# A change to a kernel

A Trainium2 kernel in raw Bass. Each change is traced through the code before it is run; then its result is given, and at the end why.

## The inputs

From the reference program:

~~~python
kernel_name = 'mk_hybrid_d4_jaxref_r8_b51f23'
~~~

The reference program's inputs, by name, type and shape:

~~~text
L0_attn_a_x: float32 [4, 1024, 128]
L0_attn_a_rms_w: float32 [128]
L0_attn_a_in_W: float32 [128, 512]
L0_attn_a_in_b: float32 [512]
L0_attn_a_conv_w: float32 [256, 4]
L0_attn_a_conv_b: float32 [256]
L0_attn_a_A_log: float32 [256, 16]
L0_attn_a_dbc_W: float32 [256, 48]
L0_attn_a_dbc_b: float32 [48]
L0_attn_a_dup_W: float32 [16, 256]
L0_attn_a_dup_b: float32 [256]
L0_attn_a_out_W: float32 [256, 128]
L0_attn_a_out_b: float32 [128]
L0_attn_b_W_attn: float32 [128, 384]
L0_attn_b_W_proj: float32 [128, 128]
L0_ffn_w_up: float32 [512, 128]
L0_ffn_w_down: float32 [128, 512]
L1_attn_a_wq: float32 [128, 128]
L1_attn_a_bq: float32 [128]
L1_attn_a_wk: float32 [128, 128]
L1_attn_a_bk: float32 [128]
L1_attn_a_wv: float32 [128, 128]
L1_attn_a_bv: float32 [128]
L1_attn_a_wo: float32 [128, 128]
L1_attn_a_bo: float32 [128]
L1_attn_b_Wq: float32 [128, 128]
L1_attn_b_bq: float32 [128]
L1_attn_b_Wk: float32 [128, 128]
L1_attn_b_bk: float32 [128]
L1_attn_b_Wv: float32 [128, 128]
L1_attn_b_bv: float32 [128]
L1_attn_b_Wo: float32 [128, 128]
L1_attn_b_bo: float32 [128]
L1_ffn_router_w: float32 [8, 128]
L1_ffn_expert_fc: float32 [8, 128, 512]
L1_ffn_expert_proj: float32 [8, 128, 512]
L2_attn_a_attn_W: float32 [128, 384]
L2_attn_a_attn_b: float32 [384]
L2_attn_a_out_W: float32 [128, 128]
L2_attn_a_out_b: float32 [128]
L2_attn_b_in_proj_w: float32 [800, 128]
L2_attn_b_conv_w: float32 [512, 4]
L2_attn_b_conv_b: float32 [512]
L2_attn_b_dt_bias: float32 [32]
L2_attn_b_A_log: float32 [32]
L2_attn_b_ln_w: float32 [256]
L2_attn_b_out_proj_w: float32 [128, 256]
L2_ffn_W1: float32 [512, 128]
L2_ffn_b1: float32 [512]
L2_ffn_W2: float32 [128, 512]
L2_ffn_b2: float32 [128]
L3_attn_a_Win: float32 [128, 128]
L3_attn_a_b_in: float32 [128]
L3_attn_a_Wg: float32 [128, 128]
L3_attn_a_bg: float32 [128]
L3_attn_a_Wout: float32 [128, 128]
L3_attn_a_bout: float32 [128]
L3_attn_a_convw: float32 [128, 3]
L3_attn_a_convb: float32 [128]
L3_attn_a_A: float32 [128, 16]
L3_attn_a_Wb: float32 [128, 16]
L3_attn_a_bb: float32 [16]
L3_attn_a_Wc: float32 [128, 16]
L3_attn_a_bc: float32 [16]
L3_attn_a_Wdt: float32 [128, 128]
L3_attn_a_bdt: float32 [128]
L3_attn_b_Wq: float32 [128, 64]
L3_attn_b_Wk: float32 [128, 16]
L3_attn_b_Wv: float32 [128, 32]
L3_attn_b_Wp: float32 [128, 128]
L3_attn_b_bp: float32 [128]
L3_ffn_w1_w: float32 [512, 128]
L3_ffn_w1_s: float32 [512]
L3_ffn_w2_w: float32 [512, 128]
L3_ffn_w2_s: float32 [512]
L3_ffn_h1_w: float32 [512, 512]
L3_ffn_h1_s: float32 [512]
L3_ffn_h2_w: float32 [512, 512]
L3_ffn_h2_s: float32 [512]
L3_ffn_w3_w: float32 [128, 512]
L3_ffn_w3_s: float32 [128]
~~~

## The kernel

This version passes the check below. Parts that the changes do not touch are left out, as marked.

~~~python
from contextlib import ExitStack, contextmanager
import numpy as np
import concourse.bass as bass
from concourse import mybir
ALU = mybir.AluOpType
ACT = mybir.ActivationFunctionType
AX = mybir.AxisListType
F32 = mybir.dt.float32
BF16 = mybir.dt.bfloat16
ds = bass.ds
LAYERS = list(range(16))
P = 128
B, S, D = 4, 1024, 128
T = B * S
NT = 512
TILES = T // NT
# ... lines 17 to 21 left out
def stage(nc, tag):
    with ExitStack() as ctx:
        sems = []
        def sb(name, shape, dt=F32):
            return ctx.enter_context(nc.sbuf_tensor(f"{tag}_{name}", shape, dt))
        def ps(name, shape):
            return ctx.enter_context(nc.psum_tensor(f"{tag}_ps_{name}", shape, F32))
        def sem(name):
            s = nc.alloc_semaphore(f"{tag}_{name}")
            sems.append(s)
            return s
# ... lines 33 to 35 left out
class Net:
    def __init__(self, nc, ctx, dram):
        self.nc, self.dram = nc, dram
        sb = lambda n, s, d=F32: ctx.enter_context(nc.sbuf_tensor(n, s, d))
        self.x = sb("x_res", [P, T])
        self.xn = sb("x_norm", [P, T])
        self.ident = sb("ident", [P, P])
        self.center = sb("center", [P, P])
        self.ones = sb("ones_over_1", [P, P])
        self.mean = sb("ones_over_d", [P, P])
        self.identb = sb("ident_bf16", [P, P], BF16)
        self.cols = sb("const_cols", [P, 8])
        self.ln_eps = self.cols[:, 0:1]
        self.rms_eps = self.cols[:, 1:2]
        self.one = self.cols[:, 2:3]
        self.zero = self.cols[:, 3:4]
        self.rms_floor = self.cols[:, 4:5]
def load_consts(net):
    nc = net.nc
    with stage(nc, "init") as (sb, ps, sem):
        loaded, made = sem("loaded"), sem("made")
        with nc.Block() as block:
            @block.sync
            def _(sp):
                sp.dma_start(net.x[:, :], net.dram["x"]).then_inc(loaded, 16)
                sp.dma_start(net.ident[:, :], net.dram["ident"]).then_inc(loaded, 16)
                sp.wait_ge(loaded, 32)
            @block.vector
            def _(dve):
                for j, v in enumerate((LN_EPS, RMS_EPS, 1.0, 0.0, RMS_FLOOR)):
                    nc.vector.memset(net.cols[:, j:j + 1], v)
                nc.vector.memset(net.ones[:, :], 1.0)
                nc.vector.memset(net.mean[:, :], 1.0 / D)
                dve.wait_ge(loaded, 32)
                nc.vector.tensor_scalar(net.center[:, :], net.ident[:, :], -1.0 / D, None, ALU.add)
                nc.vector.tensor_copy(net.identb[:, :], net.ident[:, :])
def store_out(net, out):
    nc = net.nc
    with stage(nc, "fin") as (sb, ps, sem):
        stored = sem("stored")
        with nc.Block() as block:
            @block.sync
            def _(sp):
                sp.dma_start(out, net.x[:, :]).then_inc(stored, 16)
                sp.wait_ge(stored, 16)
# ... lines 81 to 162 stand in the diff
    NW = P * FC * P
    with stage(nc, tag) as (sb, ps, sem):
        if rms_in:
            fac = sb("rms_factor", [P, T])
            layer_norm(net, tag + "_ln", ("div", RMS_FLOOR, fac))
        else:
            layer_norm(net, tag + "_ln")
        w = [sb("w_up", [P, FC * P]), sb("w_down", [P, FC * P])]
        wt = [sb("q_up", [P, FC * P]), sb("q_down", [P, FC * P])]
        neg = sb("below", [P, FC * P])
        absum = sb("abs_sum", [P, 2])
        thr = sb("threshold", [P, 4])
        bias = sb("biases", [P, 8])
        g = sb("hidden", [P, 2, FC, NT])
        gsq = sb("hidden_sq", [P, FC, NT])
        ssum = sb("sum_sq", [P, NT])
        y = sb("down", [P, T])
        msq = sb("mean_sq", [P, T]) if rms_in else None
        pw = ps("weight_sum", [P, NT])
        ph = ps("up", [P, 2, 2, NT])
        py = ps("down_acc", [P, 2, NT])
        pm = ps("ms_acc", [P, NT])
        w_in, abs_ready, wsum_ready, w_ready, chain = (sem(n) for n in (
            "weights_in", "abs_ready", "wsum_ready", "w_ready", "chain"))
        x_ready, up_ready, gelu_done, g_free = (sem(n) for n in (
            "x_ready", "up_ready", "gelu_done", "g_free"))
        ss_ready, dn_ready, dn_free, tail_a, tail_b = (sem(n) for n in (
            "ss_ready", "dn_ready", "dn_free", "tail_act", "tail_dve"))
        with nc.Block() as block:
            @block.sync
            def _(sp):
                sp.dma_start(w[0][:, :], net.dram[wup]).then_inc(w_in, 16)
                sp.dma_start(w[1][:, :].rearrange("p (k d) -> p k d", k=FC),
                             net.dram[wdn].rearrange("(k p) d -> p k d", p=P)).then_inc(w_in, 16)
                if b1:
                    sp.dma_start(bias[:, 0:4], net.dram[b1]).then_inc(w_in, 16)
                    sp.dma_start(bias[:, 4:5], net.dram[b2]).then_inc(w_in, 16)
            def down(pe, i, p):
                pe.wait_ge(gelu_done, 4 * i + 2 * p + 4)
                pe.wait_ge(dn_free, 2 * i + p + 1)
                for k in range(FC):
# ... lines 204 to 210 left out
            def _(pe):
# ... lines 212 to 214 left out
                with pe.Fori(0, TILES // 2) as i:
                    for p in range(2):
                        if rms_in:
                            pe.wait_ge(x_ready, 2 * i + p + 1)
                        for half in range(2):
                            pe.wait_ge(gelu_done, 4 * i + 2 * p + half + 1)
                            for c in range(2):
                                k = 2 * half + c
                                mm = nc.tensor.matmul(ph[:, half, c, :], wt[0][:, k * P:(k + 1) * P],
                                                      xn[:, ds((2 * i + p) * NT, NT)], start=True, stop=True)
# ... lines 225 to 229 left out
            def _(act):
                act.sem_inc(gelu_done, 2)
                with act.Fori(0, TILES // 2) as i:
                    for p in range(2):
                        act.wait_ge(g_free, 2 * i + p + 1)
                        for half in range(2):
                            act.wait_ge(up_ready, 4 * i + 2 * p + half + 1)
                            if b1:
                                for c in range(2):
                                    k = 2 * half + c
                                    a = nc.scalar.activation(g[:, p, k, :], ph[:, half, c, :],
                                                             ACT.Gelu, bias=bias[:, k:k + 1])
# ... lines 242 to 244 left out
                if rms_in:
                    nc.scalar.preload_act_table_set("natural_log_exp_and_others")
                    steps = ((ACT.Ln, {}), (ACT.Exp, dict(scale=0.5)), (ACT.Ln, dict(bias=net.rms_floor)),
                             (ACT.Exp, dict(scale=-1.0)))
                    for k, (func, more) in enumerate(steps):
                        for q in range(4):
                            if k == 0:
                                act.wait_ge(x_ready, TILES + 4 * (q + 1))
# ... lines 253 to 257 left out
            def _(dve):
                dve.wait_ge(w_in, 64 if b1 else 32)
                for m in range(2):
                    last = nc.vector.tensor_reduce(absum[:, m:m + 1], w[m][:, :], AX.X, ALU.add,
                                                   apply_absolute_value=True)
                last.then_inc(abs_ready, 1)
# ... lines 264 to 271 left out
                for m in range(2):
# ... lines 273 to 282 left out
                    nc.vector.tensor_tensor(wt[m][:, :], w[m][:, :], wt[m][:, :], ALU.add).then_inc(chain, 1)
# ... lines 284 to 288 left out
                if rms_in:
                    with dve.Fori(0, TILES) as i:
                        tok = ds(i * NT, NT)
                        nc.vector.tensor_tensor(xn[:, tok], xn[:, tok], fac[:, tok], ALU.mult).then_inc(x_ready, 1)
                with dve.Fori(0, TILES // 2) as i:
                    for p in range(2):
                        tok = ds((2 * i + p) * NT, NT)
                        if rms_in:
# ... lines 297 to 300 left out
                            nc.vector.tensor_tensor(gsq[:, 0:2, :], gsq[:, 0:2, :], gsq[:, 2:4, :], ALU.add).then_inc(chain, 1)
                            dve.wait_ge(chain, c0 + 2)
                            nc.vector.tensor_tensor(ssum[:, :], gsq[:, 0, :], gsq[:, 1, :], ALU.add).then_inc(chain, 1)
# ... lines 304 to 309 left out
                            dve.wait_ge(x_ready, TILES + (2 * i + p) * 2 + 2)
                        else:
                            dve.wait_ge(dn_ready, 2 * i + p + 1)
                            nc.vector.scalar_tensor_tensor(x[:, tok], py[:, p, :], bias[:, 4:5], x[:, tok],
                                                           ALU.add, ALU.add).then_inc(x_ready, 1)
# ... lines 315 to 317 left out
                if rms_in:
# ... lines 319 to 322 left out
                    for q in range(4):
                        part = slice(q * 2 * NT, (q + 1) * 2 * NT)
                        dve.wait_ge(tail_b, q + 1)
                        nc.vector.tensor_tensor(x[:, part], x[:, part], y[:, part], ALU.add)
HEADS = 16
# ... lines 328 to 330 left out
AHEAD = 24
TURN_COST = 1200
DECAY_SPAN = 384
def attention(net, tag, w, dq, scale, rope=False, alibi=False, decay=False, bias=False, out_bias=False):
    nc, x, xn, dram = net.nc, net.x, net.xn, net.dram
    R = HEADS * dq
# ... lines 337 to 343 left out
    with ExitStack() as ctx:
# ... lines 345 to 347 left out
        attn_project(net, tag, w, dq, rope, bias, decay, parts, v, qs, ks)
        attn_core(net, tag, w, dq, r0, scale, alibi, decay, parts, v, qs, ks, heads_out, sums)
    attn_output(net, tag, w, out_bias, heads_out, sums, rsums)
def attn_project(net, tag, w, dq, rope, bias, decay, parts, v, qs, ks):
    nc, xn, dram = net.nc, net.xn, net.dram
    R = HEADS * dq
    with stage(nc, tag + "_proj") as (sb, ps, sem):
# ... lines 355 to 368 left out
        with nc.Block() as block:
            @block.sync
            def _(sp):
                for j, n in enumerate(("wq", "wk", "wq_sw", "wk_sw")[:NW]):
                    sp.dma_start(ws[j][:, :], dram[w[n]]).then_inc(w_in, 16)
                    n_in[0] += 16
                    if bias:
                        sp.dma_start(bcol[0:R, j:j + 1], dram[w["b" + n[1:]]]).then_inc(w_in, 16)
# ... lines 377 to 379 left out
                if bias:
# ... lines 381 to 385 left out
                for b in range(B):
# ... lines 387 to 389 left out
                    for j, n in enumerate("qk"):
                        for slot in range(6):
                            sp.dma_start(parts[n].rearrange("(b h s d) t -> b s h d t", b=B, s=6, d=dq)[b, slot],
                                         part[0:R, j, PAIRS[slot][j], b * S:(b + 1) * S]).then_inc(stored, 16)
                sp.wait_ge(stored, 16 * 12 * B)
            @block.tensor
            def _(pe):
                pe.wait_ge(w_in, n_in[0])
                with pe.Fori(0, TILES) as i:
                    for j in range(2):
                        pe.wait_ge(mm_free, 2 * i + j + 1)
                        for m in range(j, NW, 2):
                            mm = nc.tensor.matmul(pq[:, m, :], ws[m][:, :], xn[:, ds(i * NT, NT)],
                                                  start=True, stop=True)
                        mm.then_inc(mm_ready, 1)
                for m in range(T // P):
                    if m % 4 == 0 and m >= 8:
                        pe.wait_ge(v_free, m // 4 - 1)
                    mm = nc.tensor.matmul(pv[:, m // 4 % 2, m % 4 * P:(m % 4 + 1) * P],
                                          xn[:, m * P:(m + 1) * P], wv[:, :], start=True, stop=True)
# ... lines 410 to 412 left out
            def _(dve):
# ... lines 414 to 418 left out
                with dve.Fori(0, B) as b:
                    for h in range(2):
                        for j in range(2):
# ... lines 422 to 424 left out
                            if rope:
                                nc.vector.scalar_tensor_tensor(t1[0:R, j, h, :], pq[0:R, j, :], bcol[0:R, j:j + 1],
                                                               tab[0:R, 0, h * NT:(h + 1) * NT], ALU.add, ALU.mult)
                                nc.vector.scalar_tensor_tensor(t2[0:R, j, h, :], pq[0:R, 2 + j, :], bcol[0:R, 2 + j:3 + j],
                                                               tab[0:R, 1, h * NT:(h + 1) * NT], ALU.add, ALU.mult
                                                               ).then_inc(made, 1)
                                dve.wait_ge(made, n + 1)
                                nc.vector.tensor_tensor(t1[0:R, j, h, :], t1[0:R, j, h, :], t2[0:R, j, h, :],
                                                        ALU.add).then_inc(val, 1)
                            elif bias:
                                nc.vector.tensor_scalar(t1[0:R, j, h, :], pq[0:R, j, :], bcol[0:R, j:j + 1], None,
                                                        ALU.add).then_inc(val, 1)
                            else:
                                nc.vector.tensor_copy(t1[0:R, j, h, :], pq[0:R, j, :]).then_inc(val, 1)
                            dve.wait_ge(val, n + 1)
                            dve.sem_inc(mm_free, 1)
                for m in range(T // P // 4):
                    dve.wait_ge(v_ready, m + 1)
                    for c in range(4):
# ... lines 444 to 446 left out
                        if bias:
                            a = nc.vector.tensor_tensor(dst, src, bv[:, :].rearrange("p (g h e) -> p g h e", g=4, e=8),
                                                        ALU.add)
# ... lines 450 to 453 left out
            def _(act):
                def first(b, m):
                    h, j = m // 2, m % 2
                    act.wait_ge(val, 4 * b + m + 1)
                    nc.scalar.activation(part[0:R, j, 0, ds(b * S + h * NT, NT)], t1[0:R, j, h, :],
                                         ACT.Copy).then_inc(hi, 1)
                def second(b, m):
                    h, j = m // 2, m % 2
                    act.wait_ge(rest, 4 * b + m + 1)
                    nc.scalar.activation(part[0:R, j, 1, ds(b * S + h * NT, NT)], t1[0:R, j, h, :],
# ... lines 464 to 471 left out
            def _(pool):
# ... lines 473 to 475 left out
                def remain(b, m):
                    h, j = m // 2, m % 2
                    pool.wait_ge(hi, 4 * b + m + 1)
                    nc.gpsimd.tensor_tensor(t1[0:R, j, h, :], t1[0:R, j, h, :], part[0:R, j, 0, ds(b * S + h * NT, NT)],
                                            ALU.subtract).then_inc(rest, 1)
                def third(b, m):
# ... lines 482 to 484 left out
                    nc.gpsimd.tensor_tensor(part[0:R, j, 2, tok], t1[0:R, j, h, :], part[0:R, j, 1, tok],
# ... lines 486 to 496 left out
def attn_core(net, tag, w, dq, r0, scale, alibi, decay, parts, v, qs, ks, heads_out, sums):
# ... lines 498 to 501 left out
    with stage(nc, tag + "_core") as (sb, ps, sem):
# ... lines 503 to 533 left out
        with nc.Block() as block:
# ... lines 535 to 595 left out
            def p2_scores(pe, n, u, kt, j):
                pe.wait_ge(b_free, 32 * n + 4 * kt + j + 1)
                for c in range(2):
                    a0, a1 = max(c * NT, kt * P), (c + 1) * NT
                    if a0 >= a1:
                        continue
# ... lines 602 to 635 left out
            def _(pe):
# ... lines 637 to 645 left out
                def one(n, u, i, left=2):
                    steps = iter([(1, k) for k in range(AHEAD, P1)] + [(1, P1)] + [(2, k) for k in range(AHEAD)])
                    at, spent, passed = next(steps), 0, 0
                    pe.wait_ge(m_in, 48 * n + 96)
                    for kt in range(KT):
                        for j in range(4):
                            p2_scores(pe, n, u, kt, j)
                            passed += P2_COST(kt)
                            while at and spent <= passed * P1_ALL / P2_ALL:
# ... lines 655 to 662 left out
                                at = next(steps, None)
# ... lines 664 to 673 left out
            def _(act):
                nc.scalar.preload_act_table_set("natural_log_exp_and_others")
                act.sem_inc(b_free, 2)
                def one(n):
                    for kt in range(KT):
                        for j in range(4):
# ... lines 680 to 682 left out
                            nc.scalar.activation(pt[:, kt % 2, j, kt * P:S], pb[j % 2][:, kt * P:S], ACT.Exp,
                                                 scale=scale).then_inc(b_free, 1)
# ... lines 685 to 757 left out
def attn_output(net, tag, w, out_bias, heads_out, sums, rsums):
    nc, x, dram = net.nc, net.x, net.dram
    with stage(nc, tag + "_out") as (sb, ps, sem):
# ... lines 761 to 764 left out
        py = ps("proj", [P, 2, NT])
# ... lines 766 to 768 left out
        with nc.Block() as block:
# ... lines 770 to 786 left out
            def _(dve):
# ... lines 788 to 791 left out
                def add(t):
                    tok = slice(t * NT, (t + 1) * NT)
                    dve.wait_ge(y_ready, t + 1)
                    if out_bias:
                        nc.vector.scalar_tensor_tensor(x[:, tok], py[:, t % 2, :], bo[:, 0:1], x[:, tok],
                                                       ALU.add, ALU.add).then_inc(y_free, 1)
                    else:
                        nc.vector.tensor_tensor(x[:, tok], py[:, t % 2, :], x[:, tok], ALU.add).then_inc(y_free, 1)
                for t in range(TILES):
# ... lines 801 to 805 left out
                    if t:
                        if t == 1:
                            dve.wait_ge(w_in, 32 if out_bias else 16)
                        add(t - 1)
                add(TILES - 1)
            @block.tensor
            def _(pe):
                pe.wait_ge(w_in, 32 if out_bias else 16)
                for t in range(TILES):
# ... lines 815 to 821 left out
def experts_ffn(net, tag, w):
    nc, x, xn, dram = net.nc, net.x, net.xn, net.dram
    NTOK = T // P
    layer_norm(net, tag + "_ln")
    with stage(nc, tag) as (sb, ps, sem):
# ... lines 827 to 832 left out
        with stage(nc, tag + "_route") as (sb2, ps2, sem2):
# ... lines 834 to 839 left out
            with nc.Block() as block:
# ... lines 841 to 847 left out
                def _(pe):
                    pe.wait_ge(routed, 16)
                    for m in range(NTOK):
                        mm = nc.tensor.matmul(pl[:, m, :], xn[:, m * P:(m + 1) * P], rw[:, :], start=True, stop=True)
# ... lines 852 to 861 left out
                def _(dve):
# ... lines 863 to 876 left out
                    for m in range(TILES):
# ... lines 878 to 884 left out
        py = ps("down", [P, NT])
        bc_ready, xm_ready, up_ready, relu_done, sq_done, dn_done, y_free = (sem(n) for n in (
            "mask", "masked", "up", "relu", "square", "down", "y_free"))
        E = EXPERTS
        with nc.Block() as block:
            @block.tensor
            def _(pe):
# ... lines 892 to 916 left out
                with pe.Fori(0, TILES) as i:
# ... lines 918 to 927 left out
            def _(act):
                act.sem_inc(relu_done, 2)
                with act.Fori(0, TILES) as i:
# ... lines 931 to 937 left out
            def _(dve):
# ... lines 939 to 942 left out
                def masked(i, e):
                    n = E * i + e
                    dve.wait_ge(bc_ready, n + 1)
                    nc.vector.tensor_tensor(xm[:, e % 2, :], pb[:, e % 2, :], xn[:, ds(i * NT, NT)],
                                            ALU.mult).then_inc(xm_ready, 1)
                with dve.Fori(0, TILES) as i:
# ... lines 949 to 961 left out
                    nc.vector.tensor_tensor(x[:, tok], py[:, :], x[:, tok], ALU.add).then_inc(y_free, 1)
def gated_ffn(net, tag):
    nc, x, xn, dram = net.nc, net.x, net.xn, net.dram
    layer_norm(net, tag + "_ln")
    with stage(nc, tag) as (sb, ps, sem):
# ... lines 967 to 972 left out
        with stage(nc, tag + "_gate") as (sb2, ps2, sem2):
# ... lines 974 to 976 left out
            with nc.Block() as block:
# ... lines 978 to 985 left out
                def _(pe):
                    pe.wait_ge(loaded, 96)
                    with pe.Fori(0, TILES) as i:
                        for k in range(HC):
                            pe.wait_ge(done, HC * i + k + 1)
                            for m in range(2):
                                mm = nc.tensor.matmul(pg[:, k % 2, m, :], w12[m][:, k * P:(k + 1) * P],
                                                      xn[:, ds(i * NT, NT)], start=True, stop=True)
                            mm.then_inc(ready, 1)
                @block.scalar
                def _(act):
                    act.wait_ge(loaded, 96)
                    nc.scalar.preload_act_table_set("silu_and_others")
                    with act.Fori(0, TILES) as i:
                        for k in range(HC):
                            act.wait_ge(ready, HC * i + k + 1)
                            act.wait_ge(done, HC * i + k + 1)
                            nc.scalar.activation(sg[:, k % 2, :], pg[:, k % 2, 0, :], ACT.Silu,
                                                 scale=sc[:, k:k + 1]).then_inc(silu, 1)
                @block.vector
                def _(dve):
                    dve.sem_inc(done, 2)
                    with dve.Fori(0, TILES) as i:
# ... lines 1009 to 1015 left out
        py = ps("out", [P, 2, NT])
        h_ready, h_done, y_ready, y_free = (sem(n) for n in ("hidden", "gelu", "y", "y_free"))
        with nc.Block() as block:
            @block.tensor
            def _(pe):
# ... lines 1021 to 1031 left out
                with pe.Fori(0, TILES // 2) as i:
# ... lines 1033 to 1043 left out
            def _(act):
                act.sem_inc(h_done, 4)
                with act.Fori(0, TILES // 2) as i:
                    for m in range(2):
                        for p in range(2):
                            for k in range(HC):
# ... lines 1050 to 1053 left out
                                nc.scalar.activation(g[m][:, p, k, :], ph[:, k, :], ACT.Gelu,
                                                     scale=sc[:, 8 + 4 * m + k:9 + 4 * m + k]).then_inc(h_done, 1)
            @block.vector
            def _(dve):
                dve.sem_inc(y_free, 2)
                dve.sem_inc(y_ready, 2)
                with dve.Fori(0, TILES // 2) as i:
                    for p in range(2):
                        tok = ds((2 * i + p) * NT, NT)
                        dve.wait_ge(y_ready, 2 * i + p + 3)
                        nc.vector.scalar_tensor_tensor(x[:, tok], py[:, p, :], sc[:, 16:17], x[:, tok],
                                                       ALU.mult, ALU.add).then_inc(y_free, 1)
NS = 16
def selective_ssm(net, tag, w, H, taps, left, rms, low_rank, a_is_log, residual):
    nc, x, xn, dram = net.nc, net.x, net.xn, net.dram
    PADDED = S + taps - 1
    with stage(nc, tag) as (sb, ps, sem):
# ... lines 1071 to 1081 left out
        with ExitStack() as fctx:
            fac = fctx.enter_context(nc.sbuf_tensor(f"{tag}_rms_factor", [P, T], F32)) if rms else None
            layer_norm(net, tag + "_ln", ("rsqrt", RMS_EPS, fac) if rms else None)
            ssm_input(net, tag, w, H, taps, left, rms, fac, gate, xs, cols, bin_, cvb, rmsw, cvw, acol, w_dbc, w_dt,
# ... lines 1086 to 1091 left out
def ssm_input(net, tag, w, H, taps, left, rms, fac, gate, xs, cols, bin_, cvb, rmsw, cvw, acol, w_dbc, w_dt, w_out,
              spread, loaded, PADDED):
    nc, x, xn, dram = net.nc, net.x, net.xn, net.dram
    with stage(nc, tag + "_in") as (sb, ps, sem):
# ... lines 1096 to 1103 left out
        with nc.Block() as block:
# ... lines 1105 to 1112 left out
            def _(pe):
                pe.wait_ge(loaded, 112)
                with pe.Fori(0, TILES // 2) as i:
                    for p in range(2):
                        tok = ds((2 * i + p) * NT, NT)
                        if rms:
                            pe.wait_ge(h_ready, 2 * i + p + 1)
                        for m in range(M):
                            n = (2 * i + p) * M + m
                            pe.wait_ge(p_free, n + 1)
                            nc.tensor.matmul(pp[:, (p * M + m) % 4, :], win[:, m * P:(m + 1) * P],
                                             hh[:, p, :] if rms else xn[:, tok], start=True, stop=True
                                             ).then_inc(p_ready, 1)
            @block.scalar
            def _(act):
# ... lines 1128 to 1131 left out
                with act.Fori(0, B) as b:
                    for p in range(2):
                        tok = ds((2 * b + p) * NT, NT)
                        for m in range(M):
                            act.wait_ge(p_ready, (2 * b + p) * M + m + 1)
                            src = pp[:, (p * M + m) % 4, :]
                            if m < H:
                                dst = xp[:, m, ds(b, 1), left + p * NT:left + (p + 1) * NT].rearrange("p o t -> p (o t)")
                                nc.scalar.activation(dst, src, ACT.Identity, bias=bin_[:, m:m + 1]).then_inc(p_free, 1)
                            else:
                                nc.scalar.activation(gate[:, m - H, tok], src, ACT.Silu,
                                                     bias=bin_[:, m:m + 1]).then_inc(p_free, 1)
# ... lines 1144 to 1148 left out
            def _(dve):
# ... lines 1150 to 1156 left out
                if rms:
                    with dve.Fori(0, TILES // 2) as i:
                        for p in range(2):
                            tok = ds((2 * i + p) * NT, NT)
                            dve.wait_ge(p_free, (2 * i + p) * M + 1)
                            nc.vector.scalar_tensor_tensor(hh[:, p, :], xn[:, tok], rmsw[:, 0:1], fac[:, tok],
                                                           ALU.mult, ALU.mult).then_inc(h_ready, 1)
                with dve.Fori(0, B) as b:
                    for h in range(H):
                        dve.wait_ge(p_free, 4 + (2 * b + 2) * M)
                        dve.wait_ge(xs_done, H * b + h + 1)
                        for k in range(taps):
                            src = xp[:, h, ds(b, 1), k:k + S].rearrange("p o t -> p (o t)")
                            last = k == taps - 1
                            dst = cv[:, 1 if last else 0, h, :]
                            if k == 0:
                                a = nc.vector.tensor_scalar(dst, src, cvw[:, h, 0:1], cvb[:, h:h + 1], ALU.mult, ALU.add)
                            else:
                                dve.wait_ge(chain, (H * b + h) * (taps - 1) + k + 1)
                                a = nc.vector.scalar_tensor_tensor(dst, src, cvw[:, h, k:k + 1], cv[:, 0, h, :],
                                                                   ALU.mult, ALU.add)
                            a.then_inc(conv if last else chain, 1)
def ssm_delta(net, tag, H, low_rank, a_is_log, xs, delta, bcp, dtb, dbb, acol, w_dbc, w_dt):
    nc = net.nc
    with stage(nc, tag + "_dt") as (sb, ps, sem):
# ... lines 1182 to 1191 left out
        with nc.Block() as block:
# ... lines 1193 to 1196 left out
            def _(pe):
                with pe.Fori(0, TILES // 2) as i:
# ... lines 1199 to 1213 left out
            def _(act):
                nc.scalar.preload_act_table_set("natural_log_exp_and_others")
                C = [0]
                if a_is_log:
                    nc.scalar.activation(acol[:, :, :], acol[:, :, :], ACT.Exp).then_inc(a_chain, 1)
                    C[0] = 1
                with act.Fori(0, TILES // 2) as i:
                    for p in range(2):
                        act.wait_ge(d_chain, 2 * (2 * i + p) + 1)
                        for h in range(H):
# ... lines 1224 to 1226 left out
                            nc.scalar.activation(ab[:, p, h, 1, :], ab[:, p, h, 0, :], ACT.Exp,
                                                 scale=-1.0).then_inc(a_chain, 1)
                            act.wait_ge(a_chain, 2 * q + C[0] + 2)
                            a = nc.scalar.activation(ab[:, p, h, 2, :], ab[:, p, h, 1, :], ACT.Ln, bias=net.one)
                        a.then_inc(l_done, 1)
            @block.vector
            def _(dve):
# ... lines 1234 to 1238 left out
                with dve.Fori(0, TILES // 2) as i:
                    for p in range(2):
# ... lines 1241 to 1243 left out
                        nc.vector.tensor_scalar(z[:, p, :], pz[:, p, :], dbb[:, 0:1], None, ALU.add).then_inc(z_done, 1)
# ... lines 1245 to 1255 left out
                    for p in range(2):
# ... lines 1257 to 1259 left out
                        for h in range(H):
                            a = nc.vector.tensor_scalar(mx[:, p, h, :], pd[:, p, h, :], dtb[:, h:h + 1], None,
                                                        ALU.add)
                        a.then_inc(d_chain, 1)
                        dve.wait_ge(l_done, t + 1)
                        nc.vector.scalar_tensor_tensor(delta[:, :, tok], mx[:, p, :, :], 0.0, ab[:, p, :, 2, :],
                                                       ALU.max, ALU.add).then_inc(d_chain, 1)
# ... lines 1267 to 1269 left out
def ssm_scan(net, tag, H, xs, delta, bcp, acol, spread):
    nc = net.nc
    R, RS = 2, 4
    NC = 3 - H
    with stage(nc, tag + "_scan") as (sb, ps, sem):
# ... lines 1275 to 1284 left out
        with nc.Block() as block:
# ... lines 1286 to 1324 left out
            def _(act):
# ... lines 1326 to 1332 left out
                with act.Fori(0, B) as b:
                    copy_b(b, 0)
                    for n in range(NS):
# ... lines 1336 to 1338 left out
                        for h in range(H):
# ... lines 1340 to 1342 left out
                            nc.scalar.activation(decay[:, (n * H + h) % R, :], delta[:, h, ds(b * S, S)], ACT.Exp,
                                                 scale=acol[:, h, n:n + 1]).then_inc(a_done, 1)
# ... lines 1345 to 1358 left out
            def _(dve):
                dve.sem_inc(scanned, R)
                dve.sem_inc(hc_done, RS)
                dve.sem_inc(y_done, R)
                dve.sem_inc(y_out, 1)
                def scan(q, m):
# ... lines 1365 to 1367 left out
                    nc.vector.tensor_tensor_scan(hs[:, m % RS, :], decay[:, m % R, :], bx[:, m % R, :], 0.0, ALU.mult,
                                                 ALU.add).then_inc(scanned, 1)
                def times_c(b, m):
# ... lines 1371 to 1374 left out
                    dve.wait_ge(scanned, q + 1 + R)
                    nc.vector.tensor_tensor(hc[:, m % R, :], hs[:, m % RS, :], pc[:, n % NC, :], ALU.mult).then_inc(hc_done, 1)
                with dve.Fori(0, B) as b:
# ... lines 1378 to 1382 left out
                    dve.wait_ge(y_done, H * NS * (b + 1) + R)
                    nc.vector.tensor_copy(xs[:, :, ds(b * S, S)], acc[:, :, :]).then_inc(y_out, 1)
def ssm_output(net, tag, H, y, gate, w_out, bout, residual):
    nc, x, xn = net.nc, net.x, net.xn
    with stage(nc, tag + "_out") as (sb, ps, sem):
        py = ps("proj", [P, 2, NT])
        gated, ready, free, added = sem("gated"), sem("ready"), sem("free"), sem("added")
        with nc.Block() as block:
# ... lines 1391 to 1406 left out
            def _(dve):
                if residual:
                    nc.vector.tensor_tensor(x[:, :], x[:, :], xn[:, :], ALU.add).then_inc(added, 1)
                    dve.wait_ge(added, 1)
                dve.sem_inc(free, 2)
                with dve.Fori(0, TILES // 2) as i:
                    for p in range(2):
                        tok = ds((2 * i + p) * NT, NT)
                        dve.wait_ge(ready, 2 * i + p + 1)
                        nc.vector.scalar_tensor_tensor(x[:, tok], py[:, p, :], bout[:, 0:1], x[:, tok],
                                                       ALU.add, ALU.add).then_inc(free, 1)
SSD_HEADS, SSD_P = 32, 8
UNITS = T // P
CPS = S // P
def ssd(net, tag):
    nc, x, xn, dram = net.nc, net.x, net.xn, net.dram
# ... lines 1423 to 1438 left out
def ssd_input(net, tag, xbc, zs, dt, w_out, PADDED, taps, DI):
    nc, xn, dram = net.nc, net.xn, net.dram
    with stage(nc, tag + "_in") as (sb, ps, sem):
# ... lines 1442 to 1451 left out
        with nc.Block() as block:
# ... lines 1453 to 1492 left out
            def _(dve):
# ... lines 1494 to 1497 left out
                for u in range(UNITS):
                    dve.wait_ge(z_silu, u + 1)
                    nc.vector.tensor_tensor(dt[:, u, :], pz[:, u % 2, DI:DI + SSD_HEADS], dtb[:, :],
                                            ALU.add).then_inc(z_free, 1)
                with dve.Fori(0, B) as b:
                    for m in range(4):
                        dve.wait_ge(p_free, 4 + 8 * b + 8)
                        dve.wait_ge(xs_done, 4 * b + m + 1)
                        for k in range(taps):
                            src = xbc[:, m, ds(b, 1), k:k + S].rearrange("p o t -> p (o t)")
                            last = k == taps - 1
# ... lines 1509 to 1516 left out
                            a.then_inc(conv if last else chain, 1)
# ... lines 1518 to 1523 left out
def ssd_steps(net, tag, dt, e_cs, e_out, e_all, csp):
# ... lines 1525 to 1527 left out
    with stage(nc, tag + "_dt") as (sb, ps, sem):
        tri = sb("triangle", [P, P])
        last = sb("last_row", [P, P])
# ... lines 1531 to 1539 left out
        with nc.Block() as block:
            @block.sync
            def _(sp):
                sp.dma_start(tri[:, :], dram["triangle"]).then_inc(loaded, 16)
                sp.dma_start(last[:, :], dram["last_row"]).then_inc(loaded, 16)
                sp.dma_start(arow[:, 0, :], dram["d2_alog"].to_broadcast((P, SSD_HEADS))).then_inc(loaded, 16)
            @block.scalar
            def _(act):
# ... lines 1548 to 1551 left out
                nc.scalar.activation(t2[:, :], t1[:, :], ACT.Exp, scale=-1.0).then_inc(c, 1)
                act.wait_ge(c, 2)
                nc.scalar.activation(t3[:, :], t2[:, :], ACT.Ln, bias=net.one).then_inc(c, 1)
                nc.scalar.activation(arow[:, :, :], arow[:, :, :], ACT.Exp).then_inc(c, 1)
                act.wait_ge(c, 8)
                nc.scalar.activation(flat(e_cs), flat(cs), ACT.Exp).then_inc(c, 1)
                nc.scalar.activation(flat(e_all), t2[:, :], ACT.Exp).then_inc(c, 1)
                nc.scalar.activation(flat(e_out), t3[:, :], ACT.Exp).then_inc(c, 1)
            @block.vector
            def _(dve):
                nc.vector.memset(csp[96:P, :], 0.0)
                dve.wait_ge(c, 4)
                nc.vector.scalar_tensor_tensor(flat(dt), flat(dt), 0.0, t3[:, :], ALU.max, ALU.add).then_inc(c, 1)
# ... lines 1565 to 1612 left out
def ssd_chunks(net, tag, xbc, dt, e_cs, e_out, e_all, csp, DI):
# ... lines 1614 to 1617 left out
    with stage(nc, tag + "_chunks") as (sb, ps, sem):
# ... lines 1619 to 1632 left out
        py, po, pst = ps("y_diag", [P, NT]), ps("y_off", [P, NT]), ps("state", [P, NT])
# ... lines 1634 to 1637 left out
        with nc.Block() as block:
# ... lines 1639 to 1715 left out
            def _(act):
                nc.scalar.preload_act_table_set("natural_log_exp_and_others")
                act.sem_inc(l_done, 2)
                def one(u, b, c, p, more):
                    for g in range(NG):
                        act.wait_ge(l_ready, NG * u + g + 1)
                        act.wait_ge(m_done, NG * u + g + 1)
                        nc.scalar.activation(dec[:, g % 2, :, :], pl[g % 2][:, :, :], ACT.Exp).then_inc(l_done, 1)
                units(act, one)
            @block.vector
            def _(dve):
# ... lines 1727 to 1741 left out
                def one(u, b, c, p, more):
# ... lines 1743 to 1757 left out
                    nc.vector.tensor_tensor(state[:, :, :], pst[:, 0:DI].rearrange("p (h e) -> p h e", e=SSD_P),
                                            state[:, :, :], ALU.add).then_inc(s_done, 1)
# ... lines 1760 to 1770 left out
def ssd_output(net, tag, xbc, zs, w_out, DI):
    nc, x = net.nc, net.x
    with stage(nc, tag + "_out") as (sb, ps, sem):
        sq = sb("squares", [P, CPS, DI])
# ... lines 1775 to 1777 left out
        py = ps("turned", [P, 2, 2, NT])
# ... lines 1779 to 1781 left out
        with nc.Block() as block:
            @block.vector
            def _(dve):
                n = [0]
                def step(a):
                    a.then_inc(c, 1)
                    n[0] += 1
                    dve.wait_ge(c, n[0])
# ... lines 1790 to 1806 left out
                def add(t):
                    dve.wait_ge(ready, t + 1)
                    nc.vector.tensor_tensor(x[:, t * NT:(t + 1) * NT], po[:, t % 2, :], x[:, t * NT:(t + 1) * NT],
                                            ALU.add).then_inc(done, 1)
# ... lines 1811 to 1817 left out
            def _(act):
                nc.scalar.preload_act_table_set("natural_log_exp_and_others")
                def root(b):
                    act.wait_ge(c, 9 * b + 5)
                    nc.scalar.activation(st[:, 3, :, :], st[:, 2, :, :], ACT.Ln, bias=net.ln_eps,
                                         scale=1.0 / DI).then_inc(c, 1)
                    act.wait_ge(c, 9 * b + 6)
                    nc.scalar.activation(st[:, 4, :, :], st[:, 3, :, :], ACT.Exp, scale=-0.5).then_inc(c, 1)
# ... lines 1826 to 1857 left out
        net = Net(nc, ctx, dram)
# ... lines 1859 to 1960 left out
def ssm_layouts(i):
# ... lines 1962 to 1984 left out
    out = {
        "s0_win": g("in_W"), "s0_a": g("A_log").reshape(2, P, NS).transpose(1, 0, 2),
        "s0_cols": cols(2, 4, bin=g("in_b"), cvb=g("conv_b"), dtb=g("dup_b"), dbb=triple(b[16:], b[:16]),
                        rms=g("rms_w"), bout=g("out_b"), cvw=g("conv_w")),
# ... lines 1989 to 2031 left out
~~~

## The check

Each version is built for the chip and then run in the instruction-level simulator with its race detector on. The run must end, and the outputs must be finite and agree with the reference within bounds. A version can fail by a data race, a semaphore race, a deadlock, NaN or inf, wrong values, a read of memory that it has not written, or a refusal by the build. The simulator fills memory that was never written with NaN and refuses most reads of bytes that still belong to an earlier tile. The race detector takes semaphore waits and drains, with what follows from them, as order. Queue order serves between TensorE's matmuls and transposes, except in the row-tile case below; on another engine it does not order a compute instruction's write after an earlier compute instruction's read, whatever the distance. It also counts as data races, when nothing orders them, two engines on one PSUM bank and 32-partition quadrant, reads included; two matmuls from different row tiles of one tiling mode into one bank and quadrant; and two Pool instructions in which different Q7 cores both read or both write the same 16 partitions, the cores being counted from each operand's start partition. A wait on an engine's compute instruction covers its earlier compute instructions. Most reads of SBUF or PSUM bytes last written under another tensor's name are refused, padding included.

## Change 1, to the kernel above

~~~diff
--- before.py
+++ after.py
@@ -81,82 +81,93 @@
 def layer_norm(net, tag, rms=None):
     nc = net.nc
     x, xn = net.x, net.xn
+    R = 4
     with stage(nc, tag) as (sb, ps, sem):
-        cen = ps("centered", [P, 2, NT])
-        var = ps("var", [P, 2, NT])
-        sq = sb("squares", [P, 2, NT])
-        lnv = sb("log_var", [P, 2, NT])
-        rstd = sb("rstd", [P, 2, NT])
-        ms = sb("mean_square", [P, 2, NT]) if rms else None
-        lms = sb("log_ms", [P, 2, NT]) if rms else None
-        root = sb("root", [P, 2, NT]) if rms else None
+        cen = ps("centered", [P, R, NT])
+        var = ps("var", [P, R, NT])
+        sq = sb("squares", [P, R, NT])
+        lnv = sb("log_var", [P, R, NT])
+        rstd = sb("rstd", [P, R, NT])
+        ms = sb("mean_square", [P, R, NT]) if rms else None
+        root = sb("root", [P, R, NT]) if rms else None
         cen_free = sem("centered_free")
         cen_ready, sq_ready, var_ready = sem("centered"), sem("squares"), sem("var")
         ln_ready, rstd_ready = sem("log_var"), sem("rstd")
-        ms_ready, lms_ready, rt_ready, f_ready = sem("ms"), sem("lms"), sem("root"), sem("factor")
-        f2_ready = sem("log_root")
+        xn_ready, ms_ready, log_ready, root_ready, logr_ready, fac_ready = (sem(n) for n in (
+            "xn", "ms", "log_ms", "root", "log_root", "factor"))
         with nc.Block() as block:
             @block.tensor
             def _(pe):
-                with pe.Fori(0, TILES // 2) as i:
-                    for p in range(2):
-                        pe.wait_ge(cen_free, 2 * i + p + 1)
-                        nc.tensor.matmul(cen[:, p, :], net.center[:, :], x[:, ds((2 * i + p) * NT, NT)],
+                for t in range(TILES + 2):
+                    if t < TILES:
+                        if t >= R:
+                            pe.wait_ge(cen_free, t - R + 1)
+                        nc.tensor.matmul(cen[:, t % R, :], net.center[:, :], x[:, t * NT:(t + 1) * NT],
                                          start=True, stop=True).then_inc(cen_ready, 1)
-                    for p in range(2):
-                        pe.wait_ge(sq_ready, 2 * i + p + 1)
-                        nc.tensor.matmul(var[:, p, :], net.mean[:, :], sq[:, p, :],
+                    if t >= 2:
+                        pe.wait_ge(sq_ready, t - 1)
+                        nc.tensor.matmul(var[:, (t - 2) % R, :], net.mean[:, :], sq[:, (t - 2) % R, :],
                                          start=True, stop=True).then_inc(var_ready, 1)
             @block.scalar
             def _(act):
                 nc.scalar.preload_act_table_set("natural_log_exp_and_others")
-                with act.Fori(0, TILES // 2) as i:
-                    for p in range(2):
-                        act.wait_ge(cen_ready, 2 * i + p + 1)
-                        nc.scalar.activation(sq[:, p, :], cen[:, p, :], ACT.Square).then_inc(sq_ready, 1)
-                    for p in range(2):
-                        act.wait_ge(var_ready, 2 * i + p + 1)
-                        nc.scalar.activation(lnv[:, p, :], var[:, p, :], ACT.Ln,
-                                             bias=net.ln_eps).then_inc(ln_ready, 1)
-                        act.wait_ge(ln_ready, 2 * i + p + 1)
-                        nc.scalar.activation(rstd[:, p, :], lnv[:, p, :], ACT.Exp,
-                                             scale=-0.5).then_inc(rstd_ready, 1)
-                        if rms:
-                            act.wait_ge(ms_ready, 2 * i + p + 1)
-                            nc.scalar.activation(lms[:, p, :], ms[:, p, :], ACT.Ln).then_inc(lms_ready, 1)
-                            act.wait_ge(lms_ready, 2 * i + p + 1)
-                            fac = rms[2][:, ds((2 * i + p) * NT, NT)]
-                            if rms[0] == "div":
-                                nc.scalar.activation(root[:, p, :], lms[:, p, :], ACT.Exp, scale=0.5).then_inc(rt_ready, 1)
-                                act.wait_ge(rt_ready, 2 * i + p + 1)
-                                nc.scalar.activation(root[:, p, :], root[:, p, :], ACT.Ln,
-                                                     bias=net.rms_floor).then_inc(f2_ready, 1)
-                                act.wait_ge(f2_ready, 2 * i + p + 1)
-                                nc.scalar.activation(fac, root[:, p, :], ACT.Exp, scale=-1.0)
-                            else:
-                                nc.scalar.activation(fac, lms[:, p, :], ACT.Exp, scale=-0.5)
+                def square(t):
+                    act.wait_ge(cen_ready, t + 1)
+                    nc.scalar.activation(sq[:, t % R, :], cen[:, t % R, :], ACT.Square).then_inc(sq_ready, 1)
+                def log_var(t):
+                    act.wait_ge(var_ready, t + 1)
+                    if t >= R:
+                        act.wait_ge(rstd_ready, t - R + 1)
+                    nc.scalar.activation(lnv[:, t % R, :], var[:, t % R, :], ACT.Ln, bias=net.ln_eps).then_inc(ln_ready, 1)
+                def inverse_root(t):
+                    act.wait_ge(ln_ready, t + 1)
+                    if t >= R:
+                        act.wait_ge(ms_ready if rms else xn_ready, t - R + 1)
+                    nc.scalar.activation(rstd[:, t % R, :], lnv[:, t % R, :], ACT.Exp, scale=-0.5).then_inc(rstd_ready, 1)
+                def log_ms(t):
+                    act.wait_ge(ms_ready, t + 1)
+                    if t >= R:
+                        act.wait_ge(fac_ready, t - R + 1)
+                    nc.scalar.activation(root[:, t % R, :], ms[:, t % R, :], ACT.Ln).then_inc(log_ready, 1)
+                def root_ms(t):
+                    act.wait_ge(log_ready, t + 1)
+                    nc.scalar.activation(root[:, t % R, :], root[:, t % R, :], ACT.Exp, scale=0.5).then_inc(root_ready, 1)
+                def log_root(t):
+                    act.wait_ge(root_ready, t + 1)
+                    nc.scalar.activation(root[:, t % R, :], root[:, t % R, :], ACT.Ln,
+                                         bias=net.rms_floor).then_inc(logr_ready, 1)
+                def factor(t):
+                    act.wait_ge(logr_ready if rms[0] == "div" else log_ready, t + 1)
+                    nc.scalar.activation(rms[2][:, t * NT:(t + 1) * NT], root[:, t % R, :], ACT.Exp,
+                                         scale=-1.0 if rms[0] == "div" else -0.5).then_inc(fac_ready, 1)
+                steps = [(0, square), (3, log_var), (4, inverse_root)]
+                if rms:
+                    steps += [(6, log_ms), (7, root_ms), (8, log_root), (9, factor)] if rms[0] == "div" else [
+                        (6, log_ms), (7, factor)]
+                for t in range(TILES + steps[-1][0]):
+                    for lag, step in steps:
+                        if 0 <= t - lag < TILES:
+                            step(t - lag)
             @block.vector
             def _(dve):
-                dve.sem_inc(cen_free, 2)
-                with dve.Fori(0, TILES // 2) as i:
-                    for p in range(2):
-                        tok = ds((2 * i + p) * NT, NT)
-                        dve.wait_ge(rstd_ready, 2 * i + p + 1)
-                        last = nc.vector.tensor_tensor(xn[:, tok], cen[:, p, :], rstd[:, p, :], ALU.mult)
-                        if rms:
-                            last.then_inc(f_ready, 1)
-                            nc.vector.tensor_tensor(ms[:, p, :], var[:, p, :], rstd[:, p, :],
-                                                    ALU.mult).then_inc(f_ready, 1)
-                            dve.wait_ge(f_ready, 4 * i + 2 * p + 2)
-                            nc.vector.tensor_tensor(ms[:, p, :], ms[:, p, :], rstd[:, p, :],
-                                                    ALU.mult).then_inc(cen_free, 1)
-                            dve.wait_ge(cen_free, 2 * i + p + 3)
-                            nc.vector.tensor_scalar(ms[:, p, :], ms[:, p, :],
-                                                    1e-19 if rms[0] == "div" else rms[1], None,
-                                                    ALU.max if rms[0] == "div" else ALU.add
-                                                    ).then_inc(ms_ready, 1)
-                        else:
-                            last.then_inc(cen_free, 1)
+                for t in range(TILES):
+                    dve.wait_ge(rstd_ready, t + 1)
+                    a = nc.vector.tensor_tensor(xn[:, t * NT:(t + 1) * NT], cen[:, t % R, :], rstd[:, t % R, :], ALU.mult)
+                    if not rms:
+                        a.then_inc(xn_ready, 1)
+                        dve.wait_ge(xn_ready, t + 1)
+                        dve.sem_inc(cen_free, 1)
+                        continue
+                    if t >= R:
+                        dve.wait_ge(log_ready, t - R + 1)
+                    nc.vector.tensor_tensor(ms[:, t % R, :], var[:, t % R, :], rstd[:, t % R, :],
+                                            ALU.mult).then_inc(cen_free, 1)
+                    dve.wait_ge(cen_free, t + 1)
+                    nc.vector.tensor_tensor(ms[:, t % R, :], ms[:, t % R, :], rstd[:, t % R, :],
+                                            ALU.mult).then_inc(xn_ready, 1)
+                    dve.wait_ge(xn_ready, t + 1)
+                    nc.vector.tensor_scalar(ms[:, t % R, :], ms[:, t % R, :], 1e-19 if rms[0] == "div" else rms[1], None,
+                                            ALU.max if rms[0] == "div" else ALU.add).then_inc(ms_ready, 1)
 def ternary_ffn(net, tag, wup, wdn, rms_in, floor, b1=None, b2=None):
     nc, x, xn = net.nc, net.x, net.xn
     FC = 4
~~~

### Trace

1. Hunk by hunk, all of it in `layer_norm`.
 - `R = 4` is new. `cen` and `var` go from `[P, 2, NT]` to `[P, R, NT]` in PSUM. `sq`, `lnv`, `rstd`, `ms` and `root` grow the same way in SBUF. `lms` is removed.
 - Semaphores: `xn_ready`, `log_ready`, `root_ready`, `logr_ready`, `fac_ready` replace `lms_ready`, `rt_ready`, `f_ready`, `f2_ready`. `cen_free` stays but loses its seed `dve.sem_inc(cen_free, 2)`.
 - TensorE: `Fori` becomes an unrolled loop `for t in range(TILES + 2)`, with the var matmul two tiles behind.
 - ScalarE: seven step functions run at lags 0, 3, 4 and, with rms, 6 and up.
 - VectorE: an unrolled loop over 8 tiles (`T` = 4096, `NT` = 512, `TILES` = 8), with `t - R + 1` waits.

2. PSUM space. One slot is 512 fp32 = 2048 bytes, one bank. `cen` takes 4 banks and `var` 4, so 8 × 2 KiB = 16 KiB, exactly what the Trainium skill's PSUM page gives per partition. In the printed `ternary_ffn`, `layer_norm` is called before `pw`, `ph`, `py` and `pm` are made. `experts_ffn` and `gated_ffn` call it before their stage. The allocations before the calls in `selective_ssm`, `ssd` and `attention` are left out. Nothing printed holds a bank at the call.

3. SBUF space. With rms the stage had 6 buffers × 4 KiB = 24 KiB; now 5 × 8 KiB = 40 KiB. The resident tensors are `x` and `xn` (32 KiB), four 512-byte matrices (2 KiB) and small ones. `ternary_ffn` adds `fac` at 16 KiB, so about 90 KiB. The `selective_ssm` sum cannot be formed from printed lines, but its growth is 16 KiB. No refusal is shown.

4. Slot reuse of `cen`. `pe.wait_ge(cen_free, t - R + 1)` stands before the matmul into `cen[:, t % R, :]`. For t = 4 it asks for 1, for t = 7 it asks for 4. With rms, the increment sits on the `ms` product, after the `xn` product that reads `cen`, and a wait on an engine's compute instruction covers its earlier compute instructions. Without rms, `dve.wait_ge(xn_ready, t + 1)` precedes `dve.sem_inc(cen_free, 1)`. The ScalarE read in `square(t-4)` precedes `inverse_root(t-4)`, whose `rstd_ready` VectorE awaited. Overwriting is ordered; the removed seed agrees with the `if t >= R` guard.

5. Slot reuse of `var`. The matmul for tile s = t - 2 needs the readers of tile s - 4 finished. At t = 6, s = 4: `cen_free` ≥ 3 has been awaited, and tile 0 is enough. At t = 8 and 9 there is no new `cen_free` wait; the last one, at t = 7, was ≥ 4, so tiles 0 to 3 are done, and s = 6 and 7 need tiles 2 and 3. Ordered, and no bank has two engines at once.

6. Slot reuse of `sq`. `square(4)` overwrites the slot the var matmul of tile 0 reads. `log_var(0)` ran in ScalarE iteration 3 and awaited `var_ready` ≥ 1. For general t, `log_var(t-4)` is in iteration t - 1. Closed.

7. Other ScalarE slots. `log_var(t)` awaits `rstd_ready` ≥ t - 3, which covers the read of `lnv` by `inverse_root(t-4)`. `inverse_root(t)` awaits `ms_ready` or `xn_ready` ≥ t - 3, covering VectorE's reads of `rstd`. `log_ms(t)` awaits `fac_ready` ≥ t - 3; `factor(t-4)` at lag 9 is in iteration t + 5, before `log_ms(t)` in t + 6, and at lag 7 it is in t + 3. The in-place steps on `root` each wait for the one before. VectorE's `ms` awaits `log_ready` ≥ t - 3. No race found in these.

8. Are the waits all satisfiable in the order written? The queues are run by hand, beginning with ScalarE.
 - Iterations 0 to 2: `square(0)`, `square(1)`, `square(2)`, needing `cen_ready` ≥ 1, 2, 3.
 - TensorE: t = 0 and 1 issue cen matmuls 0 and 1. t = 2 issues cen 2, then `pe.wait_ge(sq_ready, 1)` and var 0. t = 3 issues cen 3, then waits for `sq_ready` ≥ 2 and issues var 1. Now `cen_ready` reaches 4 and `var_ready` 2.
 - ScalarE iteration 3: `square(3)` with `cen_ready` ≥ 4 met, then `log_var(0)` with `var_ready` ≥ 1 met. `inverse_root` has t - lag = -1 and is skipped.

9. The next trip. ScalarE iteration 4 walks `steps = [(0, square), (3, log_var), (4, inverse_root)]` in that order. First comes `square(4)`, with `act.wait_ge(cen_ready, t + 1)`, that is ≥ 5. Only then `log_var(1)` and `inverse_root(0)`.
 - `cen_ready` becomes 5 only with the cen matmul of t = 4, behind `pe.wait_ge(cen_free, 1)`.
 - `cen_free` becomes 1 only in VectorE's tile 0, behind `dve.wait_ge(rstd_ready, 1)`. With rms the increment is on the `ms` product; without, it is the `sem_inc`. Both are after that wait.
 - `rstd_ready` becomes 1 only from `inverse_root(0)`, which is behind `square(4)` on ScalarE.

10. Could something break the circle? ScalarE's queue is strict FIFO by the Trainium skill's PSUM page, so `inverse_root(0)` cannot pass the waiting `square(4)`. TensorE's matmuls stay in program order. `cen_free` has no other increment: the seed of 2 is gone and the semaphore is new in the stage. There is no fifth slot, because `t % R` with R = 4 needs tile 0's slot at t = 4. Lag 4 for `inverse_root` equals R, and it is listed after `square`. The circle is closed: ScalarE waits on TensorE, TensorE on VectorE, VectorE on ScalarE, at `cen_ready` = 4, `cen_free` = 0, `rstd_ready` = 0.

11. Does it depend on timing or on `rms`? The three steps at lags 0, 3 and 4 are in every variant, and `TILES` = 8 reaches t = 4. So the first `layer_norm` call stops, whatever the schedule.

12. Ranking. Steps 4 to 7 leave no race among the instructions that run before the stop, and steps 2 and 3 show no refusal. Values never reach an output, because tile 0's `xn` is never written. The certain fault is the circular wait of step 9, met in the first normalisation. The forecast is a hang.

Verdict before the run: it deadlocks (chance of passing: 2 in 100).

### Result

The version deadlocked.

~~~text
DeadlockException: Deadlock detected!
simulate(): machine quiescent with 63 timeline(s) still parked — deadlock:
  core 0 I-105: parked on SemWait { wait: SyncWait { sync_type: semaphore, id: 101, ant_name: Some("l0_ln_centered_free"), wait_mode: sem_ge_imm, wait_value: Some(1), wait_reg: None }, receive_overhead_ns: 29 }
  core 0 I-138: parked on SemWait { wait: SyncWait { sync_type: semaphore, id: 102, ant_name: Some("l0_ln_centered"), wait_mode: sem_ge_imm, wait_value: Some(5), wait_reg: None }, receive_overhead_ns: 8 }
[cut]
~~~

## Trying a fix

Step 9 found this circle: I-105 is TensorE at `l0_ln_centered_free` ≥ 1, I-138 ScalarE at `l0_ln_centered` ≥ 5; the rest is cut. `inverse_root(0)` must precede `square(4)`. Lag 3 supplies that and, unlike moving the entry first, keeps `steps[-1][0]` the largest lag.

~~~diff
--- before.py
+++ after.py
@@ -141,5 +141,5 @@
                     nc.scalar.activation(rms[2][:, t * NT:(t + 1) * NT], root[:, t % R, :], ACT.Exp,
                                          scale=-1.0 if rms[0] == "div" else -0.5).then_inc(fac_ready, 1)
-                steps = [(0, square), (3, log_var), (4, inverse_root)]
+                steps = [(0, square), (3, log_var), (3, inverse_root)]
                 if rms:
                     steps += [(6, log_ms), (7, root_ms), (8, log_root), (9, factor)] if rms[0] == "div" else [
~~~

ScalarE iteration t - 1 now ends tile t - 4's `rstd` before `square(t)`, so `cen_free` can reach t - 3. VectorE's tile t - 4 also needs `log_ready` ≥ t - 7, given in iteration t - 2. Without rms, 11 iterations still reach `inverse_root(7)`. Slot waits and space are unchanged, and the build already reached simulation. What remains is a race or value fault that the early stop hid. Chance of passing: 91 in 100.

The patched version passed the check.

The pass confirms that the single lag removes the stop and that no race, wrong value or refusal shows behind it in the simulator; the patched version was not run on a chip. It cures the fault and adds no wait. It gives up the one-iteration gap between `log_var(t)` and `inverse_root(t)`: the Ln and the Exp that waits for it are now adjacent on ScalarE. No other printed place needs mending.

## Why change 1 failed

The lag of the step that leads to a slot's release must be below the ring's depth when the step that waits for the refill has lag 0 and is listed first. This comes from the code's waits and from ScalarE's strict FIFO on the Trainium skill's PSUM page. Before the change, ScalarE squared two tiles and finished both before squaring more, with `cen_free` seeded by 2. A chip would hang too (not run).

The trace in hindsight. The forecast was right. Step 9 decided it, and step 10 closed the circle with ScalarE's FIFO order and the missing seed. Steps 2 and 3 left space open, because allocations before some `layer_norm` calls are left out; the simulator ran, so this build had no refusal, and the patched version keeps the same buffer sizes. The slot-reuse orders of steps 4 to 7 were not exercised beyond the stop in the first run, but the patched version keeps the same waits and passes with the race detector on.

To carry over. When a loop is turned into a lagged software pipeline over a ring of R slots, walk each engine's order at trip R: the step that leads to the slot's release must be issued before the step that waits for the refill, so here its lag must be below R.
